# A change to a kernel

A Trainium2 kernel in raw Bass. Each change is traced through the code before it is run; then its result is given, and at the end why.

## The inputs

The reference program's inputs, by name, type and shape:

~~~text
x: float32 [8192, 64]
adj: int32 [8192, 8192]
L0_gnn_W: float32 [2, 64, 64]
L0_gnn_lin_w: float32 [2, 128, 32]
L0_gnn_lin_b: float32 [2, 32]
L0_gnn_attn: float32 [2, 32, 1]
L0_gnn_mlp_w: float32 [192, 64]
L0_gnn_mlp_b: float32 [64]
L1_gnn_weight: float32 [128, 64]
L1_gnn_bias: float32 [64]
~~~

## The kernel

This version passes the check below. Parts that the changes do not touch are left out, as marked.

~~~python
import concourse.bass as bass
from concourse import mybir
from contextlib import ExitStack
FP32 = mybir.dt.float32
BF16 = mybir.dt.bfloat16
FP16 = mybir.dt.float16
FP8 = mybir.dt.float8e4
I32 = mybir.dt.int32
U32 = mybir.dt.uint32
U8 = mybir.dt.uint8
I8 = mybir.dt.int8
ALU = mybir.AluOpType
# ... lines 13 to 15 left out
P = 128
N = 8192
C = 64
CE = C + 1
HID = 32
T = N // P
# ... lines 22 to 24 left out
CHJ = 1024
NCH = N // CHJ
QC = CHJ // 256
TC = CHJ // P
RG1 = 512
IT1 = RG1 // P
NG1 = N // RG1
RG2 = 1024
IT2 = RG2 // P
NG2 = N // RG2
CB = CHJ * RG1 // P
WC = 3 * CE
ONE = 0x38383838
FSC = 4096.0
class Chain:
    def __init__(self, eng, sem, base=0):
        self.eng, self.sem, self.base, self.k = eng, sem, base, 0
    def step(self, ins):
        self.k += 1
        ins.then_inc(self.sem, 1)
        wait_apart(self.eng, self.sem, self.base + self.k)
def wait_apart(eng, sem, value):
    eng.wait_ge(sem, value)
    eng.nop(nofuse=True)
def prime(eng, *sems, by=1):
    for sem in sems:
        eng.sem_inc(sem, by)
def wait_primed(eng, sem, value):
    wait_apart(eng, sem, value + 1)
def gnn_program(nc, x, adj, w, lin_w, lin_b, attn, mlp_w, mlp_b, w1, bias1, out):
    ctx = ExitStack()
    with ctx:
        def sb(name, shape, dt):
            return ctx.enter_context(nc.sbuf_tensor(name, shape, dt))
        def sem(name):
            return ctx.enter_context(nc.semaphore(name))
        codes_d = nc.dram_tensor("codes_d", (NG1, NCH, P, CB), U8).ap()
        h0_d = nc.dram_tensor("h0_d", (P, T * C), FP32).ap()
        xres_d = nc.dram_tensor("xres_d", (P, T * C), FP32).ap()
        urow = sb("urow", [P, N], FP32)
        wsplit = sb("wsplit", [P, T, 2 * WC], BF16)
        hw = sb("hw", [P, T, CE], FP32)
# ... lines 67 to 69 left out
        expv = sb("expv", [P, T, 2], FP32)
        meanw = sb("meanw", [P, CE], FP32)
        sm = sb("sm", [P, 8 * T], FP32)
        rsum = sb("rsum", [P, IT2, 2, CE], FP32)
        pa = sb("pa", [P, IT2, CE], FP32)
        pb = sb("pb", [P, IT2, CE], FP32)
# ... lines 76 to 91 left out
        b1b = sb("b1b", [P, C], FP32)
        region = sb("region", [P, 80 * 1024], U8)
        def at(off, n, dt):
            return region[:, off:off + n].bitcast(dt)
        KB = 1024
        bank = [ctx.enter_context(nc.psum_tensor(f"bank{i}", [P, 512], FP32)) for i in range(8)]
        ht = at(0, 32 * KB, FP32)[0:C, :]
        xr = at(32 * KB, 16 * KB, FP32).rearrange("p (t c) -> p t c", c=C)
        h0 = at(48 * KB, 16 * KB, FP32).rearrange("p (t c) -> p t c", c=C)
        tmp = at(64 * KB, 16 * KB, FP32)
# ... lines 102 to 110 left out
        def layer_norm(dve, act, name, dst):
            s_c, s_cen, s_sq, s_rv, s_sd, s_h = (sem(f"{name}_{x}") for x in
# ... lines 113 to 117 left out
            def on_vector(dve):
# ... lines 119 to 121 left out
                nc.vector.tensor_tensor(cen, xr, bc(mean), ALU.subtract).then_inc(s_cen, 1)
# ... lines 123 to 135 left out
        x_in = sem("x_loaded")
        wts = sem("weights_loaded")
        const = sem("constants_made")
        la_p, la_s, wa_p, wa_s = sem("lin_attn_product"), sem("lin_attn_copied"), sem("w_attn_product"), sem("w_attn_copied")
        lbs, h0_st, prep = sem("bias_spread"), sem("h0_stored"), sem("x_bias_chain")
        ln0_v, ln0_s, ln0_done = layer_norm(None, None, "ln0", hw[:, :, 0:C])
        NW = 16
        with nc.Block() as block:
            @block.sync
            def _(sp):
                sp.dma_start(pairs(xr), x_v).then_inc(x_in, 16)
                sp.dma_start(waug[:, 0:2, 0:C], w.rearrange("l c o -> c l o")).then_inc(wts, 16)
                sp.dma_start(waug[:, :, C + 2:], mlp_w.rearrange("(l c) o -> c l o", c=C)).then_inc(wts, 16)
                sp.dma_start(w1s[:, :], w1).then_inc(wts, 16)
                for l in range(2):
                    sp.dma_start(wt[:, l, :], w[l].rearrange("c o -> o c"), allow_slow_non_contiguous=True).then_inc(wts, 16)
                    sp.dma_start(lwt[:, l, :], lin_w[l].rearrange("c h -> h c"), allow_slow_non_contiguous=True).then_inc(wts, 16)
                sp.dma_start(att[:, :], attn.rearrange("l h o -> h (l o)"), allow_slow_non_contiguous=True).then_inc(wts, 16)
                sp.dma_start(lb[:, :], lin_b.rearrange("l h -> h l"), allow_slow_non_contiguous=True).then_inc(wts, 16)
                sp.dma_start(mlpb[:, :], mlp_b.partition_broadcast(P)).then_inc(wts, 16)
# ... lines 156 to 162 stand in the diff
                nc.gpsimd.memset(identf[:, :], 0.0).then_inc(const, 1)
                nc.gpsimd.memset(zeros[:, :], 0.0).then_inc(const, 1)
                nc.gpsimd.memset(onesf[:, :], 1.0).then_inc(const, 1)
                pool.wait_ge(const, 3)
                nc.gpsimd.affine_select(out=identf[:, :], in_=identf[:, :], compare_op=ALU.not_equal, fill=1.0,
                                        base=0, pattern=[[-1, P]], channel_multiplier=1).then_inc(const, 1)
                pool.wait_ge(const, 4)
                nc.gpsimd.tensor_copy(identb[:, :], identf[:, :]).then_inc(const, 1)
            @block.scalar
            def _(act):
# ... lines 173 to 182 stand in the diff
                nc.vector.tensor_copy(la[:, :, :], bank[0][0:C, 0:4].rearrange("p (l k) -> p l k", k=2)).then_inc(la_s, 1)
                dve.wait_ge(wa_p, 1)
                ch = Chain(dve, wa_s)
                ch.step(nc.vector.tensor_copy(waug[:, 0:2, C:C + 2], bank[1][0:C, 0:4].rearrange("p (l k) -> p l k", k=2)))
                ch.step(nc.vector.tensor_copy(cb[:, :], bank[2][:, 0:2]))
                ch.step(nc.vector.tensor_copy(wub[:, :, :], waug[:, 0:2, C + 1:C + 2].to_broadcast([C, 2, P])))
            @block.tensor
            def _(pe):
                pe.wait_ge(wts, NWT)
                for l in range(2):
                    for k in range(2):
                        last = nc.tensor.matmul(bank[0][0:C, 2 * l + k:2 * l + k + 1],
                                                lwt[:, l, C * (1 - k):C * (2 - k)], att[:, l:l + 1], start=True, stop=True)
                last.then_inc(la_p, 1)
                pe.wait_ge(la_s, 1)
                for l in range(2):
                    nc.tensor.matmul(bank[1][0:C, 2 * l:2 * l + 2], wt[:, l, :], la[:, l, :], start=True, stop=True)
                pe.wait_ge(lbs, 1)
                for l in range(2):
                    last = nc.tensor.matmul(bank[2][:, l:l + 1], lbb[:, l, :], att[:, l:l + 1], start=True, stop=True)
                last.then_inc(wa_p, 1)
        def boundary(l):
            s = lambda n: sem(f"b{l}_{n}")
            loaded, negp, expd, h_ready = s("loaded"), s("neg_part"), s("exp_done"), s("h_ready")
            vch, htp, hte = s("vchain"), s("h_transposed"), s("h_copied")
# ... lines 208 to 215 stand in the diff
            if not gat:
                ln_v, ln_s, ln_done = layer_norm(None, None, "ln1", nx[:, :, C:2 * C])
            minp = lambda k: tmp[:, (k % 2) * 512:(k % 2 + 1) * 512].rearrange("p (t c) -> p t c", c=C)
            expo = lambda k: tmp[:, 1024 + (k % 2) * 512:1024 + (k % 2 + 1) * 512].rearrange("p (t c) -> p t c", c=C)
            vmax, vmall = sm[:, 6 * T:6 * T + 1], sm[:, 6 * T + 1:6 * T + 2]
# ... lines 221 to 249 stand in the diff
                        if k >= 2:
                            pe.wait_ge(hte, k - 1)
                        if l > 0:
                            pe.wait_ge(h_ready, k // 2 + 1)
                        for i in range(4):
                            last = nc.tensor.transpose(bank[k % 2][0:C, i * P:(i + 1) * P], hw[:, 4 * k + i, 0:C], identf[:, :])
                        last.then_inc(htp, 1)
                    transposes(0)
                    for k in range(NB):
# ... lines 259 to 261 left out
                        if k >= 2:
                            pe.wait_ge(out_v2, k - 1)
# ... lines 264 to 267 left out
                        for i in range(4):
# ... lines 269 to 273 left out
                            last = nc.tensor.matmul(bank[6 + k % 2][:, i * C:(i + 1) * C], lhs, waug[:, l, C + 2:],
                                                    start=True, stop=True)
                        last.then_inc(prod, 1)
                    if gat:
                        pe.wait_ge(col, 1)
                        nc.tensor.matmul(bank[0][:, 0:CE], onesf[:, :], meanw[:, :], start=True, stop=True).then_inc(colp, 1)
                @block.scalar
                def _(act):
                    def exp_part(k):
                        if l > 0:
                            act.wait_ge(negp, k + 1)
                            nc.scalar.activation(expo(k), minp(k), ACT.Exp).then_inc(expd, 1)
                    exp_part(0)
                    for k in range(NB):
                        if k % 2 == 0 and k // 2 + 1 < HB:
                            exp_part(k // 2 + 1)
                        if gat:
                            act.wait_ge(prod, k + 1)
                            nc.scalar.activation(urow[:, 512 * k:512 * (k + 1)], bank[2 + k % 2][:, :], ACT.Identity,
                                                 bias=cb[:, l:l + 1])
                            pw = bank[4 + k % 2][:, 0:4 * (C + 2)].rearrange("p (t c) -> p t c", c=C + 2)
                            nc.scalar.activation(hw[:, 4 * k:4 * k + 4, 0:C], pw[:, :, 0:C], ACT.Copy)
                            nc.scalar.activation(vu[:, 4 * k:4 * k + 4, :], pw[:, :, C:C + 2], ACT.Copy).then_inc(out_a, 1)
                    if gat:
                        act.wait_ge(ea, 1)
                        nc.scalar.activation(rowf[:, :, :], rowf[:, :, :], ACT.Exp)
                        nc.scalar.activation(expv[:, :, :], expv[:, :, :], ACT.Exp).then_inc(eb, 1)
# ... lines 301 to 303 left out
                def _(dve):
                    ch = Chain(dve, vch)
                    def rows_finish_a(k):
                        ts = slice(8 * k, 8 * k + 8)
# ... lines 308 to 310 left out
                        nc.vector.tensor_scalar(minp(k), hw[:, ts, 0:C], 0.0, None, ALU.min).then_inc(negp, 1)
                    def rows_finish_b(k):
                        ts = slice(8 * k, 8 * k + 8)
# ... lines 314 to 316 left out
                        nc.vector.scalar_tensor_tensor(hw[:, ts, 0:C], h0[:, ts, :], ALPHA, hw[:, ts, 0:C],
                                                       ALU.mult, ALU.add).then_inc(h_ready, 1)
# ... lines 319 to 329 left out
                    for k in range(NB):
# ... lines 331 to 337 left out
                        nc.vector.tensor_tensor(xr[:, 4 * k:4 * k + 4, :], xr[:, 4 * k:4 * k + 4, :],
                                                bank[6 + k % 2][:, 0:4 * C].rearrange("p (t c) -> p t c", c=C),
                                                ALU.add).then_inc(out_v2, 1)
                    dve.wait_ge(out_v2, NB)
                    if gat:
                        dve.wait_ge(out_a, NB)
# ... lines 344 to 346 left out
                        nc.vector.tensor_reduce(meanw[:, :], hw[:, :, :].rearrange("p t c -> p c t"), AX.X, ALU.add).then_inc(col, 1)
# ... lines 348 to 352 left out
                        ch.step(nc.vector.tensor_scalar(zt, vu[:, :, 1], cv, None, ALU.add))
                        ch.step(nc.vector.tensor_scalar(z2, zt, ALPHA, None, ALU.mult))
                        ch.step(nc.vector.tensor_tensor(mx, zt, z2, ALU.max))
                        ch.step(nc.vector.scalar_tensor_tensor(rowf[:, :, 0], zt, SHIFT, mx, ALU.subtract, ALU.subtract))
                        nc.vector.tensor_tensor(rowf[:, :, 1], z2, mx, ALU.subtract).then_inc(ea, 1)
# ... lines 358 to 364 stand in the diff
                        big = ht_all[:, 0:T * C].rearrange("p (t c) -> p t c", c=C)
                        ch.step(nc.vector.tensor_scalar(big, nx[:, :, C:2 * C], FSC, None, ALU.mult))
# ... lines 367 to 380 stand in the diff
            hwt = hw[:, bass.ds(g * nt, nt), :]
            f = rowf[:, bass.ds(g * nt, nt), :]
            a, b = pa[:, 0:nt, :], pb[:, 0:nt, :]
            ch.step(nc.gpsimd.tensor_tensor(a, rsum[:, 0:nt, 0, :], f[:, :, 0:1].to_broadcast([P, nt, CE]), ALU.mult))
            ch.step(nc.gpsimd.tensor_tensor(b, rsum[:, 0:nt, 1, :], f[:, :, 1:2].to_broadcast([P, nt, CE]), ALU.mult))
# ... lines 386 to 389 left out
            nc.gpsimd.tensor_tensor(hwt, a, b, ALU.add).then_inc(used, 1)
        def masks(dve, m8, s8, on, off, on_ready, off_ready, base):
            nc.vector.scalar_tensor_tensor(on, s8, ONE, m8, ALU.bitwise_and, ALU.bitwise_and).then_inc(on_ready, 1)
            wait_primed(dve, on_ready, base + 1)
            nc.vector.scalar_tensor_tensor(off, m8, ONE, on, ALU.bitwise_and, ALU.bitwise_xor).then_inc(off_ready, 1)
        def columns(buf, n_gh, it):
            v = buf.bitcast(FP8).rearrange("k (g q i b) -> k g q b i", g=n_gh, q=QC, b=2)
            gh, r = it // IT1, it % IT1
            q, b = r // 2, r % 2
            return [v[:, gh, t // 2, t % 2, 256 * q:256 * (q + 1)].rearrange("k (p b) -> k b p", b=2)[:, b, :]
                    for t in range(TC)]
        def first_layer():
            s = lambda n: sem(f"f_{n}")
            two = lambda n: [sem(f"f_{n}{i}") for i in range(2)]
            adj_in, coded, tp_done = two("adj_loaded"), two("coded"), two("codes_transposed")
            sgn, on_r, off_r, used = s("signs"), two("on_ready"), two("off_ready"), two("masks_used")
# ... lines 406 to 411 stand in the diff
            sbuf_ = [at(56 * KB + i * 4 * KB, 4 * KB, I8) for i in range(2)]
            onb = [at(64 * KB + i * 4 * KB, 4 * KB, U8) for i in range(2)]
            offb = [at(72 * KB + i * 4 * KB, 4 * KB, U8) for i in range(2)]
            adj_v = adj.rearrange("(g t p) j -> g p t j", t=IT1, p=P)
            H = NCH // 2
            acc = bank[0:4]
            with nc.Block() as block:
                @block.sync
                def _(sp):
                    with sp.Fori(0, NG1) as g:
                        for c in range(NCH):
                            wait_primed(sp, coded[c % 2], g * H + c // 2)
                            sp.dma_start(adjb[c % 2], adj_v[g, :, :, c * CHJ:(c + 1) * CHJ]).then_inc(adj_in[c % 2], 16)
                @block.scalar
                def _(act):
                    prime(act, *m_st, by=16)
                    with act.Fori(0, NG1) as g:
                        for c in range(NCH):
                            wait_primed(act, on_r[c % 2], g * H + c // 2)
                            sv = sbuf_[c % 2].rearrange("k (q i b) -> k q b i", q=QC, b=2)
                            for t in range(TC):
                                last = nc.scalar.activation(sv[:, t // 2, t % 2, :], urow[:, bass.ds(g * RG1, RG1)], ACT.Sign,
                                                            bias=negv[:, c * TC + t:c * TC + t + 1], scale=-1.0)
                            last.then_inc(sgn, 1)
                            for h in range(2):
                                wait_primed(act, out_of[2 * (c % 2) + h], g * H + c // 2 + 1)
                            act.dma_start(codes_d[g, c], mbuf[c % 4]).then_inc(m_st[c % 4], 16)
                    for i in range(4):
                        act.wait_ge(m_st[i], 16 * (1 + NG1 * NCH // 4))
                @block.vector
                def _(dve):
                    prime(dve, *coded, *on_r, *off_r, *out_of, acc_out)
                    def convert(g, c):
                        wait_apart(dve, adj_in[c % 2], (g * H + c // 2 + 1) * 16)
# ... lines 446 to 453 stand in the diff
                                wait_primed(dve, tp_done[c % 2], (g * H + c // 2) * 2 + h + 1)
                                nc.vector.tensor_copy(mbuf[c % 4].bitcast(U32)[:, 512 * h:512 * (h + 1)],
                                                      bank[4 + b][:, :].bitcast(U32)).then_inc(out_of[b], 1)
                            for h in range(2):
                                wait_primed(dve, out_of[2 * (c % 2) + h], g * H + c // 2 + 1)
                            wait_apart(dve, sgn, g * NCH + c + 1)
                            wait_primed(dve, used[c % 2], (g * H + c // 2) * IT1)
# ... lines 461 to 464 left out
                        wait_primed(dve, joined, g)
                        for it in range(IT1):
                            wait_primed(dve, used[1], (g * H + H - 1) * IT1 + it + 1)
                            nc.vector.tensor_reduce(rsum[:, it, :, :], acc[it][:, 0:2 * WC].rearrange(
# ... lines 469 to 480 stand in the diff
                @block.tensor
                def _(pe):
                    prime(pe, *tp_done, *used)
                    def transposes(g, c):
                        wait_primed(pe, coded[c % 2], g * H + c // 2 + 1)
                        cv = code[c % 2].bitcast(BF16).rearrange("p (t q k) -> p t q k", t=IT1, q=QC)
                        for h in range(2):
                            b = 2 * (c % 2) + h
                            wait_primed(pe, out_of[b], g * H + c // 2)
                            tp = bank[4 + b][:, :].bitcast(BF16)
                            for q in range(2):
                                for t in range(IT1):
                                    last = nc.tensor.transpose(tp[:, q * 512 + t * P:q * 512 + (t + 1) * P],
                                                               cv[:, t, 2 * h + q, :], identb[:, :])
                            last.then_inc(tp_done[c % 2], 1)
                    def group(g, last):
# ... lines 497 to 502 stand in the diff
                            for it in range(IT1):
                                if c == 0:
                                    nc.tensor.matmul(acc[it][:, 0:2 * WC], identb[:, :], zeros[:, 0:2 * WC], start=True, stop=False,
                                                     skip_group_check=True)
                                on_c, off_c = columns(onb[c % 2], 1, it), columns(offb[c % 2], 1, it)
                                for t in range(TC):
                                    nc.tensor.matmul(acc[it][:, 0:WC], on_c[t], wsplit[:, c * TC + t, 0:WC], start=False,
                                                     stop=False, skip_group_check=True)
                                    end = nc.tensor.matmul(acc[it][:, WC:2 * WC], off_c[t], wsplit[:, c * TC + t, WC:2 * WC], start=False,
                                                           stop=(c == NCH - 1 and t == TC - 1), skip_group_check=True)
                                end.then_inc(used[c % 2], 1)
                    transposes(0, 0)
                    with pe.Fori(0, NG1 - 1) as g:
                        group(g, False)
                    group(NG1 - 1, True)
        def later_layer():
            s = lambda n: sem(f"s_{n}")
# ... lines 520 to 525 stand in the diff
            H = NCH // 2
            GH = IT2 // IT1
            with nc.Block() as block:
                @block.sync
                def _(sp):
                    with sp.Fori(0, NG2) as g:
                        for c in range(NCH):
                            wait_primed(sp, off_r[c % 2], g * H + c // 2)
                            sp.dma_start(mbuf[c % 2].rearrange("p (a x) -> p a x", a=GH),
                                         codes_d[bass.ds(g * GH, GH), c].rearrange("a p x -> p a x")).then_inc(m_in[c % 2], 16)
                @block.scalar
                def _(act):
                    with act.Fori(0, NG2) as g:
                        for c in range(NCH):
                            wait_primed(act, on_r[c % 2], g * H + c // 2)
                            sv = sbuf_[c % 2].rearrange("k (a q i b) -> k q b a i", a=GH, q=QC, b=2)
                            for t in range(TC):
                                last = nc.scalar.activation(sv[:, t // 2, t % 2, :, :],
                                                            urow[:, bass.ds(g * RG2, RG2)].rearrange("p (a i) -> p a i", a=GH),
                                                            ACT.Sign, bias=negv[:, c * TC + t:c * TC + t + 1], scale=-1.0)
                            last.then_inc(sgn, 1)
# ... lines 547 to 567 stand in the diff
                        rows_join(pool, nc, g, IT2, None, joined, pch)
                @block.tensor
                def _(pe):
# ... lines 571 to 576 stand in the diff
                                    wait_primed(pe, acc_out[it], g)
                                    nc.tensor.matmul(bank[it][:, 0:2 * WC], identb[:, :], zeros[:, 0:2 * WC], start=True, stop=False,
                                                     skip_group_check=True)
                                on_c, off_c = columns(onb[c % 2], GH, it), columns(offb[c % 2], GH, it)
                                for t in range(TC):
                                    nc.tensor.matmul(bank[it][:, 0:WC], on_c[t], wsplit[:, c * TC + t, 0:WC], start=False,
                                                     stop=False, skip_group_check=True)
                                    end = nc.tensor.matmul(bank[it][:, WC:2 * WC], off_c[t], wsplit[:, c * TC + t, WC:2 * WC], start=False,
                                                           stop=(c == NCH - 1 and t == TC - 1), skip_group_check=True)
# ... lines 586 to 597 stand in the diff
                @block.sync
# ... lines 599 to 623 stand in the diff
                            nc.vector.reciprocal(nonb[:, 0:nt], av[:, :, 2 * C])
                            ch.step(nc.vector.tensor_reduce(pa[:, 0:nt, 0:C], av[:, :, 0:2 * C].rearrange(
                                "p t (j c) -> p t c j", j=2), AX.X, ALU.add))
                            nc.vector.scalar_tensor_tensor(dst, pa[:, 0:nt, 0:C], 1.0 / FSC,
# ... lines 628 to 650 stand in the diff
            NB = 16
            nt = [at(i * 2 * KB, 2 * KB, FP32) for i in range(2)]
            with nc.Block() as block:
                @block.tensor
                def _(pe):
                    def transposes(k):
                        if k >= 2:
                            pe.wait_ge(cp, k - 1)
                        for i in range(4):
                            last = nc.tensor.transpose(bank[k % 2][:, i * P:(i + 1) * P], nx[:, 4 * k + i, :], identf[:, :])
                        last.then_inc(tp, 1)
                    transposes(0)
                    for k in range(NB):
                        if k + 1 < NB:
                            transposes(k + 1)
                        pe.wait_ge(cp, k + 1)
                        if k >= 2:
                            pe.wait_ge(ad, k - 1)
                        for i in range(4):
                            last = nc.tensor.matmul(bank[2 + k % 2][:, i * C:(i + 1) * C], nt[k % 2][:, i * P:(i + 1) * P], w1s[:, :],
                                                    start=True, stop=True)
                        last.then_inc(pr, 1)
                @block.scalar
                def _(act):
                    for k in range(NB):
                        act.wait_ge(tp, k + 1)
                        if k >= 2:
                            act.wait_ge(pr, k - 1)
                        nc.scalar.activation(nt[k % 2], bank[k % 2][:, :], ACT.Copy).then_inc(cp, 1)
                @block.vector
                def _(dve):
                    for k in range(NB):
                        dve.wait_ge(pr, k + 1)
                        nc.vector.tensor_tensor(xr[:, 4 * k:4 * k + 4, :], xr[:, 4 * k:4 * k + 4, :],
                                                bank[2 + k % 2][:, 0:4 * C].rearrange("p (t c) -> p t c", c=C),
                                                ALU.add).then_inc(ad, 1)
                @block.sync
                def _(sp):
                    for k in range(4):
                        sp.wait_ge(ad, 4 * k + 4)
                        sp.dma_start(out_v[:, 8 * k:8 * k + 8, :], pairs(xr)[:, 8 * k:8 * k + 8, :]).then_inc(st, 16)
                    sp.wait_ge(st, 64)
# ... lines 693 to 716 left out
~~~

## The check

Each version is built for the chip and then run in the instruction-level simulator with its race detector on. The run must end, and the outputs must be finite and agree with the reference within bounds. A version can fail by a data race, a semaphore race, a deadlock, NaN or inf, wrong values, a read of memory that it has not written, or a refusal by the build. The simulator fills memory that was never written with NaN and refuses most reads of bytes that still belong to an earlier tile. The race detector takes semaphore waits and drains, with what follows from them, as order. Queue order serves between TensorE's matmuls and transposes, except in the row-tile case below; on another engine it does not order a compute instruction's write after an earlier compute instruction's read, whatever the distance. It also counts as data races, when nothing orders them, two engines on one PSUM bank and 32-partition quadrant, reads included; two matmuls from different row tiles of one tiling mode into one bank and quadrant; and two Pool instructions in which different Q7 cores both read or both write the same 16 partitions, the cores being counted from each operand's start partition. A wait on an engine's compute instruction covers its earlier compute instructions. Most reads of SBUF or PSUM bytes last written under another tensor's name are refused, padding included.

## Change 1, to the kernel above

~~~diff
--- before.py
+++ after.py
@@ -156,7 +156,6 @@
                 sp.dma_start(b1b[:, :], bias1.partition_broadcast(P)).then_inc(wts, 16)
                 sp.wait_ge(ln0_done, 1)
                 sp.dma_start(h0_d.rearrange("p (t c) -> p t c", c=C), hw[:, :, 0:C]).then_inc(h0_st, 16)
-                sp.wait_ge(h0_st, 16)
             NWT = 16 * 11
             @block.gpsimd
             def _(pool):
@@ -173,10 +172,10 @@
                 ln0_s(act)
             @block.vector
             def _(dve):
+                dve.wait_ge(x_in, 16)
+                ln0_v(dve)
                 dve.wait_ge(wts, NWT)
                 nc.vector.tensor_copy(lbb[:, :, :], lb[:, :].unsqueeze(2).to_broadcast([HID, 2, P])).then_inc(lbs, 1)
-                dve.wait_ge(x_in, 16)
-                ln0_v(dve)
                 dve.wait_ge(ln0_done, 1)
                 nc.vector.tensor_tensor(xr, xr, mlpb[:, :].unsqueeze(1).to_broadcast([P, T, C]), ALU.add).then_inc(prep, 1)
                 dve.wait_ge(la_p, 1)
@@ -208,8 +207,7 @@
             prod, out_a, out_v2 = s("products"), s("taken_by_scalar"), s("taken_by_vector")
             vm, vall, col, colp, mean_ok = s("v_max_part"), s("v_max"), s("col_sum"), s("col_product"), s("mean_ready")
             ea, eb = s("exp_args"), s("exps")
-            wdone, pch, stored = s("w_split"), s("pool_chain"), s("stored")
-            ones = s("ones_set")
+            stored = s("stored")
             NB = 16
             HB = 8
             gat = l < 2
@@ -221,29 +219,19 @@
             cv = sm[:, 6 * T + 2:6 * T + 3]
             rden = sm[:, 5 * T:6 * T]
             ht_all = at(0, 32 * KB, FP32)
-            def split(ch, eng, s):
-                base = s * 2 * KB
-                for k in range(8):
-                    ts = slice(8 * k, 8 * k + 8)
-                    full = tmp[:, base:base + 8 * CE].rearrange("p (t c) -> p t c", c=CE)
-                    rest = tmp[:, base + KB:base + KB + 8 * CE].rearrange("p (t c) -> p t c", c=CE)
-                    part = [wsplit[:, ts, s * WC + j * CE:s * WC + (j + 1) * CE] for j in range(3)]
-                    ch.step(eng.tensor_tensor(full, hw[:, ts, :],
-                                              expv[:, ts, s:s + 1].to_broadcast([P, 8, CE]), ALU.mult))
-                    ch.step(eng.tensor_copy(part[0], full))
-                    ch.step(eng.tensor_tensor(rest, full, part[0], ALU.subtract))
-                    ch.step(eng.tensor_copy(part[1], rest))
-                    ch.step(eng.tensor_tensor(part[2], rest, part[1], ALU.subtract))
             with nc.Block() as block:
                 @block.sync
                 def _(sp):
                     if l > 0:
+                        sp.wait_ge(h0_st, 16)
                         sp.dma_start(h0, h0_d.rearrange("p (t c) -> p t c", c=C)).then_inc(loaded, 16)
                         sp.dma_start(xr, xres_d.rearrange("p (t c) -> p t c", c=C)).then_inc(loaded, 16)
                     if gat:
-                        sp.wait_ge(out_v2, NB)
-                        sp.dma_start(xres_d.rearrange("p (t c) -> p t c", c=C), xr).then_inc(stored, 16)
-                        sp.wait_ge(stored, 16)
+                        for k in range(4):
+                            ts = slice(16 * k, 16 * k + 16)
+                            sp.wait_ge(out_v2, 4 * (k + 1))
+                            sp.dma_start(xres_d.rearrange("p (t c) -> p t c", c=C)[:, ts, :], xr[:, ts, :]).then_inc(stored, 16)
+                        sp.wait_ge(stored, 64)
                 @block.tensor
                 def _(pe):
                     def transposes(k):
@@ -358,7 +346,6 @@
                         dve.wait_ge(colp, 1)
                         ch.step(nc.vector.tensor_scalar(meanw[:, :], bank[0][:, 0:CE], 1.0 / N, None, ALU.mult))
                         dve.wait_ge(eb, 1)
-                        split(Chain(dve, wdone), nc.vector, 0)
                     else:
                         ln_v(dve)
                         dve.wait_ge(ln_done, 1)
@@ -367,14 +354,26 @@
                         ch.step(nc.vector.tensor_copy(wf16[:, :, 0:C], big))
                         ch.step(nc.vector.tensor_tensor(wf16[:, :, C:2 * C], big, wf16[:, :, 0:C], ALU.subtract))
                         ch.step(nc.vector.memset(wf16[:, :, 2 * C:2 * C + 1], 1.0))
-                        ch.step(nc.vector.tensor_tensor(xr, xr, b1b[:, :].unsqueeze(1).to_broadcast([P, T, C]), ALU.add))
                 @block.gpsimd
                 def _(pool):
                     if gat:
                         pool.wait_ge(vm, 1)
                         nc.gpsimd.partition_all_reduce(vmall, vmax, P, RMAX).then_inc(vall, 1)
-                        pool.wait_ge(eb, 1)
-                        split(Chain(pool, pch), nc.gpsimd, 1)
+        SPLIT = 5
+        def split(ch, eng, s, c, full, rest):
+            ts = slice(TC * c, TC * (c + 1))
+            part = [wsplit[:, ts, s * WC + j * CE:s * WC + (j + 1) * CE] for j in range(3)]
+            ch.step(eng.tensor_tensor(full, hw[:, ts, :], expv[:, ts, s:s + 1].to_broadcast([P, TC, CE]), ALU.mult))
+            ch.step(eng.tensor_copy(part[0], full))
+            ch.step(eng.tensor_tensor(rest, full, part[0], ALU.subtract))
+            ch.step(eng.tensor_copy(part[1], rest))
+            ch.step(eng.tensor_tensor(part[2], rest, part[1], ALU.subtract))
+        def split_on(ch, c):
+            flat = rsum[:, :, :, :].rearrange("p t s c -> p (t s c)")
+            split(ch, nc.vector, 0, c, flat[:, 0:TC * CE].rearrange("p (t c) -> p t c", c=CE),
+                  flat[:, TC * CE:2 * TC * CE].rearrange("p (t c) -> p t c", c=CE))
+        def split_off(ch, c):
+            split(ch, nc.gpsimd, 1, c, pa[:, :, :], pb[:, :, :])
         def rows_join(pool, nc, g, nt, ready, used, psem):
             STEPS = 5
             ch = Chain(pool, psem, g * STEPS)
@@ -406,6 +405,7 @@
             out_of = [s(f"copied_bank{i}") for i in range(4)]
             m_st = [s(f"codes_stored{i}") for i in range(4)]
             acc_out, joined, pch = s("sums_taken"), s("rows_joined"), s("pool_chain")
+            w_on, w_off = s("on_side_split"), s("off_side_split")
             adjb = [at(i * 16 * KB, 16 * KB, I32).rearrange("p (t j) -> p t j", t=IT1) for i in range(2)]
             code = [at(32 * KB + i * 4 * KB, 4 * KB, FP8) for i in range(2)]
             mbuf = [at(40 * KB + i * 4 * KB, 4 * KB, U8) for i in range(4)]
@@ -446,8 +446,11 @@
                         wait_primed(dve, tp_done[c % 2], (g * H + c // 2) * 2)
                         nc.vector.tensor_scalar(code[c % 2], adjb[c % 2].rearrange("p t j -> p (t j)"), 0.0, 1.5,
                                                 ALU.max, ALU.min, saturate=False).then_inc(coded[c % 2], 1)
-                    def group(g, last):
-                        for c in range(NCH):
+                    ws = Chain(dve, w_on)
+                    def group(g, first=False, last=False):
+                        for c in range(NCH):
+                            if first:
+                                split_on(ws, c)
                             wait_apart(dve, m_st[c % 4], (g * 2 + c // 4 + 1) * 16)
                             for h in range(2):
                                 b = 2 * (c % 2) + h
@@ -469,12 +472,16 @@
                                 "p (s j c) -> p s c j", s=2, j=3), AX.X, ALU.add).then_inc(acc_out, 1)
                     convert(0, 0)
                     convert(0, 1)
-                    with dve.Fori(0, NG1 - 1) as g:
-                        group(g, False)
-                    group(NG1 - 1, True)
+                    group(0, first=True)
+                    with dve.Fori(1, NG1 - 1) as g:
+                        group(g)
+                    group(NG1 - 1, last=True)
                 @block.gpsimd
                 def _(pool):
                     prime(pool, joined)
+                    ws = Chain(pool, w_off)
+                    for c in range(NCH):
+                        split_off(ws, c)
                     with pool.Fori(0, NG1) as g:
                         wait_primed(pool, acc_out, (g + 1) * IT1)
                         rows_join(pool, nc, g, IT1, acc_out, joined, pch)
@@ -497,6 +504,8 @@
                         for c in range(NCH):
                             if not (last and c + 1 >= NCH):
                                 transposes(g, c + 1)
+                            pe.wait_ge(w_on, SPLIT * (c + 1))
+                            pe.wait_ge(w_off, SPLIT * (c + 1))
                             wait_primed(pe, off_r[c % 2], g * H + c // 2 + 1)
                             if c == 0:
                                 wait_primed(pe, acc_out, g * IT1)
@@ -520,6 +529,7 @@
             two = lambda n: [sem(f"s_{n}{i}") for i in range(2)]
             m_in, on_r, off_r, used = two("codes_loaded"), two("on_ready"), two("off_ready"), two("masks_used")
             sgn, joined, pch = s("signs"), s("rows_joined"), s("pool_chain")
+            w_on, w_off = s("on_side_split"), s("off_side_split")
             acc_out = [s(f"sums_taken{i}") for i in range(IT2)]
             mbuf, sbuf_, onb, offb = ([at((8 * i + 16 * k) * KB, 8 * KB, dt) for i in range(2)]
                                       for k, dt in enumerate((U8, I8, U8, U8)))
@@ -547,21 +557,38 @@
                 @block.vector
                 def _(dve):
                     prime(dve, *on_r, *off_r, *acc_out)
-                    with dve.Fori(0, NG2) as g:
-                        for c in range(NCH):
-                            wait_apart(dve, m_in[c % 2], (g * H + c // 2 + 1) * 16)
-                            wait_apart(dve, sgn, g * NCH + c + 1)
-                            wait_primed(dve, used[c % 2], (g * H + c // 2) * IT2)
-                            masks(dve, mbuf[c % 2].bitcast(U32), sbuf_[c % 2].bitcast(U32), onb[c % 2].bitcast(U32),
-                                  offb[c % 2].bitcast(U32), on_r[c % 2], off_r[c % 2], g * H + c // 2)
+                    ws = Chain(dve, w_on)
+                    def chunk(g, c):
+                        n = g * H + c // 2
+                        wait_apart(dve, m_in[c % 2], (n + 1) * 16)
+                        wait_apart(dve, sgn, g * NCH + c + 1)
+                        wait_primed(dve, used[c % 2], n * IT2)
+                        masks(dve, mbuf[c % 2].bitcast(U32), sbuf_[c % 2].bitcast(U32), onb[c % 2].bitcast(U32),
+                              offb[c % 2].bitcast(U32), on_r[c % 2], off_r[c % 2], n)
+                    def group(g, first=False, last=False):
+                        for c in range(1, NCH):
+                            if first:
+                                split_on(ws, c)
+                            chunk(g, c)
+                        if not last:
+                            chunk(g, NCH)
                         wait_primed(dve, joined, g)
                         for it in range(IT2):
                             wait_primed(dve, used[1], (g * H + H - 1) * IT2 + it + 1)
                             nc.vector.tensor_reduce(rsum[:, it, :, :], bank[it][:, 0:2 * WC].rearrange(
                                 "p (s j c) -> p s c j", s=2, j=3), AX.X, ALU.add).then_inc(acc_out[it], 1)
+                    split_on(ws, 0)
+                    chunk(0, 0)
+                    group(0, first=True)
+                    with dve.Fori(1, NG2 - 1) as g:
+                        group(g)
+                    group(NG2 - 1, last=True)
                 @block.gpsimd
                 def _(pool):
                     prime(pool, joined)
+                    ws = Chain(pool, w_off)
+                    for c in range(NCH):
+                        split_off(ws, c)
                     with pool.Fori(0, NG2) as g:
                         for it in range(IT2):
                             wait_primed(pool, acc_out[it], g + 1)
@@ -571,6 +598,8 @@
                     prime(pe, *used)
                     with pe.Fori(0, NG2) as g:
                         for c in range(NCH):
+                            pe.wait_ge(w_on, SPLIT * (c + 1))
+                            pe.wait_ge(w_off, SPLIT * (c + 1))
                             wait_primed(pe, off_r[c % 2], g * H + c // 2 + 1)
                             for it in range(IT2):
                                 if c == 0:
@@ -586,12 +615,16 @@
                                 end.then_inc(used[c % 2], 1)
         def mean_layer():
             s = lambda n: sem(f"m_{n}")
-            two = lambda n: [sem(f"m_{n}{i}") for i in range(2)]
-            m_in, mixed, eq, used = two("codes_loaded"), two("mixed"), two("equal_one"), two("masks_used")
+            S4 = 4
+            four = lambda n: [sem(f"m_{n}{i}") for i in range(S4)]
+            m_in, mixed, eq, used = four("codes_loaded"), four("mixed"), four("equal_one"), four("masks_used")
+            biased = s("bias_added")
             taken = [s(f"sums_taken{i}") for i in range(3)]
             rd, vch = s("degree_inverted"), s("vchain")
-            mbuf, ebuf = ([at((8 * i + 16 * k) * KB, 8 * KB, U8) for i in range(2)] for k in range(2))
-            H = NCH // 2
+            spare = wsplit[:, :, :].rearrange("p t c -> p (t c)")[:, T * (2 * C + 1):].bitcast(U8)
+            mbuf = [spare[:, 8 * i * KB:8 * (i + 1) * KB] for i in range(S4)]
+            ebuf = [at(8 * i * KB, 8 * KB, U8) for i in range(S4)]
+            H = NCH // S4
             GH = IT2 // IT1
             MC = 2 * C + 1
             with nc.Block() as block:
@@ -599,25 +632,25 @@
                 def _(sp):
                     with sp.Fori(0, NG2) as g:
                         for c in range(NCH):
-                            wait_primed(sp, mixed[c % 2], g * H + c // 2)
-                            sp.dma_start(mbuf[c % 2].rearrange("p (a x) -> p a x", a=GH),
-                                         codes_d[bass.ds(g * GH, GH), c].rearrange("a p x -> p a x")).then_inc(m_in[c % 2], 16)
+                            wait_primed(sp, mixed[c % S4], g * H + c // S4)
+                            sp.dma_start(mbuf[c % S4].rearrange("p (a x) -> p a x", a=GH),
+                                         codes_d[bass.ds(g * GH, GH), c].rearrange("a p x -> p a x")).then_inc(m_in[c % S4], 16)
                 @block.vector
                 def _(dve):
                     prime(dve, *mixed, *taken)
                     with dve.Fori(0, NG2) as g:
                         for c in range(NCH):
-                            n = g * H + c // 2
-                            wait_apart(dve, m_in[c % 2], (n + 1) * 16)
-                            wait_primed(dve, used[c % 2], n * IT2)
-                            m32, e32 = mbuf[c % 2].bitcast(U32), ebuf[c % 2].bitcast(U32)
+                            n = g * H + c // S4
+                            wait_apart(dve, m_in[c % S4], (n + 1) * 16)
+                            wait_primed(dve, used[c % S4], n * IT2)
+                            m32, e32 = mbuf[c % S4].bitcast(U32), ebuf[c % S4].bitcast(U32)
                             nc.vector.scalar_tensor_tensor(e32, m32, 1, m32, ALU.logical_shift_left,
-                                                           ALU.bitwise_xor).then_inc(mixed[c % 2], 1)
-                            wait_primed(dve, mixed[c % 2], n + 1)
-                            nc.vector.tensor_scalar(e32, e32, 0x08080808, None, ALU.bitwise_and).then_inc(eq[c % 2], 1)
+                                                           ALU.bitwise_xor).then_inc(mixed[c % S4], 1)
+                            wait_primed(dve, mixed[c % S4], n + 1)
+                            nc.vector.tensor_scalar(e32, e32, 0x08080808, None, ALU.bitwise_and).then_inc(eq[c % S4], 1)
                         for k in range(3):
                             nt = min(3, IT2 - 3 * k)
-                            wait_primed(dve, used[1], (g * H + H - 1) * IT2 + 3 * k + nt)
+                            wait_primed(dve, used[S4 - 1], (g * H + H - 1) * IT2 + 3 * k + nt)
                             av = bank[k][:, 0:nt * MC].rearrange("p (t c) -> p t c", c=MC)
                             dst = nx[:, bass.ds(g * IT2 + 3 * k, nt), 0:C]
                             ch = Chain(dve, vch, g * 3 + k)
@@ -628,23 +661,26 @@
                                                            nonb[:, 0:nt].unsqueeze(2).to_broadcast([P, nt, C]),
                                                            ALU.mult, ALU.mult).then_inc(taken[k], 1)
                             wait_primed(dve, taken[k], g + 1)
+                @block.gpsimd
+                def _(pool):
+                    nc.gpsimd.tensor_tensor(xr, xr, b1b[:, :].unsqueeze(1).to_broadcast([P, T, C]), ALU.add).then_inc(biased, 1)
                 @block.tensor
                 def _(pe):
                     prime(pe, *used)
                     with pe.Fori(0, NG2) as g:
                         for c in range(NCH):
-                            wait_apart(pe, eq[c % 2], g * H + c // 2 + 1)
+                            wait_apart(pe, eq[c % S4], g * H + c // S4 + 1)
                             for it in range(IT2):
                                 k, o = it // 3, (it % 3) * MC
                                 if c == 0 and it % 3 == 0:
                                     wait_primed(pe, taken[k], g)
                                     nc.tensor.matmul(bank[k][:, 0:3 * MC], identb[:, :], zeros[:, 0:3 * MC], start=True, stop=False,
                                                      skip_group_check=True)
-                                cols = columns(ebuf[c % 2], GH, it)
+                                cols = columns(ebuf[c % S4], GH, it)
                                 for t in range(TC):
                                     end = nc.tensor.matmul(bank[k][:, o:o + MC], cols[t], wf16[:, c * TC + t, :], start=False,
                                                            stop=(c == NCH - 1 and t == TC - 1), skip_group_check=True)
-                                end.then_inc(used[c % 2], 1)
+                                end.then_inc(used[c % S4], 1)
         def finish():
             s = lambda n: sem(f"o_{n}")
             tp, cp, pr, ad, st = s("transposed"), s("copied"), s("products"), s("added"), s("stored")
~~~

### Trace

1. Hunks in order.
 - Setup block, SP: the closing `sp.wait_ge(h0_st, 16)` goes. The store reads `hw[:, :, 0:C]` into `h0_d`.
 - Setup block, Vector: `x_in` wait and `ln0_v` move ahead of the `wts` wait and the `lbb` copy.
 - `boundary`: semaphores `wdone`, `pch`, `ones` go; `split` leaves; SP waits `h0_st` only under `if l > 0`; the `xres_d` store becomes four slices on `stored`; the `xr` bias add leaves Vector; Pool loses its `eb` wait.
 - New `split`, `split_on` (scratch `rsum`) and `split_off` (scratch `pa`, `pb`).
 - `first_layer`, `later_layer`: semaphores `w_on`, `w_off`; splits per chunk; PE waits on both; Vector's trips peeled; in `later_layer`, chunk 0 of the next group runs before the sums are taken.
 - `mean_layer`: four buffers, `mbuf` in the tail of `wsplit`, `ebuf` in `region` 0 to 32 KiB, bias add on Pool with `biased`.

2. Setup Vector order: can the swap deadlock? `ln0_v` needs `x_in` and the Scalar half; Scalar's body is only `ln0_s(act)`. SP queues every weight DMA before it waits on `ln0_done`, so `wts` reaches 176 regardless. PE waits for `lbs`, then Vector for `la_p`, which PE raises before needing `lbs`. No cycle appears.

3. Removed wait on `h0_st`: which accesses did it hold back? The DMA reads `hw[:, :, 0:C]`, 64 x 64 fp32 per partition, and writes `h0_d`. Reading `h0_d` back is covered: `if l > 0: sp.wait_ge(h0_st, 16)` stands directly before `sp.dma_start(h0, h0_d...)`. That is the DRAM side only.

4. The SBUF side: who writes `hw` next? In `boundary(0)`, `gat` is true (0 < 2), and Scalar runs `nc.scalar.activation(hw[:, 4 * k:4 * k + 4, 0:C], pw[:, :, 0:C], ACT.Copy)` for k = 0 to 15. At k = 0 it overwrites tiles 0 to 3, exactly bytes the DMA reads.
 Its printed waits: `act.wait_ge(prod, k + 1)`, raised by PE matmuls. Those follow the transposes (which only read `hw`) and the copies raising `hte`. At l = 0 `exp_part` does nothing and PE's `h_ready` wait is skipped. SP at l = 0 skips its `h0_st` wait too and goes to `out_v2 >= 4`. No printed wait on `h0_st` lies on the path to the k = 0 write.

5. Could something else close this? `ln0_done` precedes the DMA's issue, so it says nothing about its end. The block's end joins the engines, and the kernel relies on that for compute work: the last `joined` is awaited by nobody inside its block. For a DMA, SP's instruction stream finishes at issue; the Trainium skill's DMA page says that the full completion semaphore is the ordering a kernel author has, and that compute and DMA engines otherwise run apart. The code follows that elsewhere: `sp.wait_ge(stored, 64)`, the `m_st` waits at the end of Scalar, `sp.wait_ge(st, 64)`. So a write-after-read pair stands unordered on `hw`. Setup lines 259 to 273 and 331 to 337 are only partly printed; the verdict does not assume a wait there.

6. Is it merely theoretical in time? The store moves 128 x 64 runs of 256 bytes, 2 MiB, at least several microseconds. Vector's bias add and small matmuls take some of that. The detector asks for order rather than distance, so timing does not close it.

7. `xres_d` slices: at slice k = 0, `out_v2 >= 4` means `xr` tiles 0 to 15 are done, and `ts` is 0 to 16; at k = 3, `out_v2 >= 16` and tiles 48 to 63. Counts match, and 4 x 16 = 64 is awaited.

8. Split scratch: `rsum` holds 8 x 2 x 65 = 1040 floats per partition; two halves of 520 fill it. `pa` and `pb` are 520 each. Vector first writes `rsum` by reduction only after all eight splits, each closed by `Chain`. Pool's `rows_join` in group 0 overwrites `hw`, read by Vector's splits; it waits `acc_out`, raised by Vector after those chained splits. Ordered.

9. PE waits: at c = 0 `w_on >= 5`, at c = 7 `w_on >= 40`; each split makes five steps, so 40 in all. In later trips the waits hold at once. Vector's split c precedes chunk c, and Pool depends on nobody for its 40, so no cycle.

10. `later_layer`, `chunk(g, NCH)`: n = 4g + 4, buffer 0, `sgn` wait 8g + 9, `used[0]` wait (4g + 4) x 8. For g = 0: 9 and 32; PE reaches 32 after chunk 6 of group 0. Scalar needs `on_r[0]` at 4, raised by chunk 6. The next group starts at c = 1, and the last omits the extra chunk. Totals: 8 chunks x 8 groups. Consistent.

11. `mean_layer`: H = 2; at g = 0, c = 4, SP waits `mixed[0]` at 1 (primed 2), raised by chunk 0's shift, the only reader of `mbuf`. `used[3]` at the end is (2g + 1) x 8 + 3k + nt, which is chunk 7's count. The spare starts at 64 x 129 = 8256 elements, 16512 bytes, a multiple of 4; 16704 elements remain, 33408 bytes against 32768. How `wf16` lies in `wsplit` is left out.

12. Bias on Pool: `xr` is 32 to 48 KiB, `ebuf` ends at 32 KiB, both operands are in SBUF, and `finish` reads `xr` in the next block, after the engines join. Nothing overlaps.

13. The unordered pair on `hw` (DMA read of the `h0_d` store against Scalar's first copy in `boundary(0)`) comes earliest in the program. The rest traced clean. The forecast is a data race, with the residual chance that a block's end also waits for DMAs.

Verdict before the run: it fails with a data race (chance of passing: 24 in 100).

### Result

The version failed with a data race.

~~~text
RaceCondition: Single-core race (core 0)
WRITE(hw) without proper synchronization with prior op READ(hw) that updates h0_stored to 16, but this WRITE only waited on h0_stored >= 0. The prior op is SDMA packets on HWDGE queue of SP (qSPDynamicHW) engines 0,1,2,3,4,5,6,7,8,9,10,11,12,13,14,15 (#11 on engine 0).
Prior Instruction I-65 :  SP DMACopy wait:S[ln0_done]>=1 out=[dt.float32@h0_d_set:[[64, 8192], [1, 1], [1, 64]]] in=[dt.float32@hw_set:[[4160, 128], [65, 64], [1, 64]]] queue=qSPDynamicHW mode=Copy oob_is_err=True cce_op=AluOpType.bypass single_packet=False ant_dge_precooked=False  update:S[h0_stored]+=16
Current Instruction I-437 : ACT Activation out=[dt.float32@hw_set:[[4160, 128], [65, 4], [1, 64]]] in=[dt.float32@bank4_set:[[512, 128], [66, 4], [1, 64]], 0, 1, 0] func=ActivationFunctionType.Copy 
~~~

## Trying a fix

Step 4 found this fault: I-437 is Scalar's `ACT.Copy` from `bank4` at k = 0 in `boundary(0)`; I-65 is the `h0_d` store, still reading `hw[:, :, 0:C]`. Its `h0_stored` reaches 16, while the write knows only 0. The dropped `sp.wait_ge(h0_st, 16)` opened it.

~~~diff
--- before.py
+++ after.py
@@ -273,4 +273,6 @@
                             nc.scalar.activation(expo(k), minp(k), ACT.Exp).then_inc(expd, 1)
                     exp_part(0)
+                    if l == 0:
+                        act.wait_ge(h0_st, 16)
                     for k in range(NB):
                         if k % 2 == 0 and k // 2 + 1 < HB:
~~~

Scalar now waits for the store's full 16 before its first write to `hw`, and later writers follow through `out_a` or the block's end. The store is already queued in the setup block, so no cycle arises. SP's own wait for reading `h0_d` back stays. A left-out Vector write to column C likely misses the DMA's bytes. The larger risk is a second fault in the split or four-buffer code, though its counts trace clean. Chance of passing: 82 in 100.

The patched version passed the check.

The pass confirms that Scalar's wait on `h0_st` orders the store's read of `hw` before the copies; the patched version was not run on a chip. The patch cures the fault. In `boundary(0)`, Scalar's writes, and what waits on them, now follow the store; the setup block still does not wait for it. "at k = 0" is likely, not shown: `bank4` serves every even k. The forecast's Vector write to column C is a guess at left-out lines. No other printed place needs mending.

## Why change 1 failed

The rule comes from the message together with the Trainium skill's DMA page: a DMA's data counts as moved once its full completion increment has arrived, not at its issue. The block's end supplied no such wait here. Before the change, SP's wait held the setup block open until the store had finished; the wait put back under `if l > 0` comes too late for Scalar's writes in `boundary(0)`.

A chip could be harmed too: the Trainium skill's architecture page calls unsynced concurrent access to the same memory a real hazard, and a late read would store new products in `h0_d` in place of h0 (not run).

The trace in hindsight. The forecast was right. Steps 3 to 5 decided it: step 4 found the k = 0 write with no wait on `h0_st`, and step 5 refused to let the block's end stand for the DMA. Step 5 is false in "Setup lines 259 to 273 and 331 to 337": those stand in `boundary`, in its PE and Vector bodies. Step 5 also has the DMA page say "compute and DMA engines otherwise run apart"; that page's ordering rule is given for a DMA after a DMA, and the independence of engines is the architecture page's. The result settles step 13's doubt that "a block's end also waits for DMAs", and shows that no left-out line in `boundary` waits on `h0_st` for this write. The patched version's pass shows that no second fault was hidden behind it in this check.

To carry over. When the wait on a DMA store's completion is moved to the consumer of the stored copy, look also for the next compute write to the store's SBUF source: it must be ordered after that completion too.
